# A change to a kernel

A Trainium2 kernel in raw Bass. Each change is traced through the code before it is run; then its result is given, and at the end why.

## The inputs

The reference program's inputs, by name, type and shape:

~~~text
L0_attn_a_hidden_states: float32 [2, 512, 512]
L0_attn_a_q_codes: int32 [512, 4096]
L0_attn_a_q_scales: float32 [4, 4096]
L0_attn_a_k_codes: int32 [512, 1024]
L0_attn_a_k_scales: float32 [4, 1024]
L0_attn_a_v_codes: int32 [512, 1024]
L0_attn_a_v_scales: float32 [4, 1024]
L0_attn_a_o_codes: int32 [4096, 512]
L0_attn_a_o_scales: float32 [32, 512]
L0_attn_b_Wq: float32 [512, 512]
L0_attn_b_Wk: float32 [512, 128]
L0_attn_b_Wv: float32 [512, 128]
L0_attn_b_Wo: float32 [512, 512]
L0_ffn_gate_w: float32 [8, 512]
L0_ffn_lora_A: float32 [8, 64, 512]
L0_ffn_lora_B: float32 [8, 512, 64]
~~~

## The kernel

This version passes the check below. Parts that the changes do not touch are left out, as marked.

~~~python
from contextlib import ExitStack
import numpy as np
import concourse.bass as bass
from concourse import mybir
F32 = mybir.dt.float32
F16 = mybir.dt.float16
BF16 = mybir.dt.bfloat16
I32 = mybir.dt.int32
U32 = mybir.dt.uint32
ALU = mybir.AluOpType
ACT = mybir.ActivationFunctionType
AX = mybir.AxisListType.X
P = 128
B, S, D = 2, 512, 512
TOK = B * S
NT = TOK // P
# ... lines 17 to 19 left out
A_HEADS, KV_HEADS, A_HD = 32, 8, 128
# ... lines 21 to 25 left out
X_UP = 2.0 ** 10
W_UP = 2.0 ** 10
PROJ_DN = 2.0 ** -18
PROJ_DN_B = 2.0 ** -15
P_UP = 2.0 ** 15
MASKED = -1e30
S_OFF = [0, P, 3 * P, 6 * P]
TRI = 10 * P
S_BANK = [(0, 0), (1, 0), (0, P), (2, 0)]
S_ORDER = (0, 2, 1, 3)
S_PLACE = {0: 0, 2: 1, 1: 2, 3: 3}
BANK_PLACES = ((0, 2), (2, 3), (3, 4))
P_BLOCKS = 20
P_STEP = 6
HI_AT = [15, 10, 5, 0]
LO_AT = [4, 3, 2, 1]
LO_STEP = 5
A_ORDER = (3, 0, 2, 1)
# ... lines 44 to 65 stand in the diff
HALF = NT // 2
GATE_BANK = [5, 7]
MT_BANK = [2, 0]
CTX_BANK = 5
B_PT_BANK = [[3, 4, 7], [3, 6, 7]]
LOTS = (("lora_a", "gate", "lora_b"), ("b_q", "b_kv", "b_o"))
WEIGHTS = LOTS[0] + LOTS[1]
W_COLS = {"lora_a": KT * EXPERTS * RANK, "lora_b": KT * D, "b_q": KT * D, "b_kv": KT * 2 * KV_HEADS * B_HD,
# ... lines 74 to 92 stand in the diff
    ctx = ExitStack()
    with ctx:
        def sb(name, shape, dt):
            return ctx.enter_context(nc.sbuf_tensor(name, shape, dt))
        def sem(name):
            return ctx.enter_context(nc.semaphore(name))
        bank = [ctx.enter_context(nc.psum_tensor(f"bank{i}", [P, 512], F32)) for i in range(8)]
        x = sb("x", [P, NT, D], F32)
        xt_hi = sb("xt_hi", [P, KT, TOK], F16)
        xt_lo = sb("xt_lo", [P, KT, TOK], F16)
        xn = sb("xn", [P, 2, D], F32)
        ident = sb("ident", [P, P], F32)
        ident_h = sb("ident_h", [P, P], F16)
        ident_b = sb("ident_b", [P, P], BF16)
        mask_f = sb("mask_f", [P, P], F32)
        mask_b = sb("mask_b", [P, P], BF16)
        cos_b = sb("cos_b", [P, ST, B_HD // 2], F32)
        sin_b = sb("sin_b", [P, ST, 2, B_HD // 2], F32)
# ... lines 111 to 166 left out
        rt2 = sa("rt2", [P, 2, S], F32)
# ... lines 168 to 176 left out
        raw = {"lora_a": qcode_f.rearrange("p g n -> p (g n)"), "lora_b": qscale[:].rearrange("p g n -> p (g n)"),
# ... lines 178 to 239 left out
        q_w, kv_w, o_w = sem("q_w"), sem("kv_w"), sem("o_w")
        proj_ps, proj_read, rot_ready, rothi_done, rot_done, vhi_done = (sem(n) for n in (
            "proj_ps", "proj_read", "rot_ready", "rothi_done", "rot_done", "vhi_done"))
# ... lines 243 to 245 left out
        ctx_ps, ctxhi_done, ctx_done, o_ps, o_added = (sem(n) for n in (
            "ctx_ps", "ctxhi_done", "ctx_done", "o_ps", "o_added"))
# ... lines 248 to 316 left out
        def _(pool):
# ... lines 318 to 335 left out
            def deq_kv(j, i, n):
                pool.wait_ge(kv_code, j + 1)
                pool.wait_ge(d_wscale["kv"], 32 * j + 32)
                flat = lambda a: a[:, i].rearrange("p g n -> p (g n)")
                dequant(n, flat(kvcode_f), flat(kvscale), flat(wkv_hi), flat(wkv_lo)).then_inc(kv_w, 1)
            def deq_q(j, h, n):
                pool.wait_ge(q_code, j + 1)
                pool.wait_ge(d_wscale["q"], 16 * j + 16)
                c = slice(h * P, (h + 1) * P)
                dequant(n, qcode_f[:, :, c], qscale[:, :, c], wq_hi[:, :, c], wq_lo[:, :, c]).then_inc(q_w, 1)
            def deq_o(j, half, g, n):
                pool.wait_ge(o_code, j + 1)
                pool.wait_ge(d_wscale["o"], 16 * j + 16)
                dequant(n, ocode_f[:, g], oscale[:, g], wo_hi[:, half, g], wo_lo[:, half, g]).then_inc(o_w, 1)
            def rope_add(j, name):
                u = ROT_OF[PROJ_AT[name]]
                pool.wait_ge(proj_read, 12 * j + PROJ_AT[name] + 1)
                pool.tensor_tensor(rt1[:, u % 2], rt1[:, u % 2], rt2[:, u % 2], ALU.add).then_inc(rot_ready, 1)
            def rope_lo(j, name):
                u = ROT_OF[PROJ_AT[name]]
                kind, i = name
                hi, lo = (k_hi, k_lo) if kind == "k" else (q_hi, q_lo)
                pool.wait_ge(rothi_done, 10 * j + u + 1)
# ... lines 359 to 399 stand in the diff
            ln_rsqrt(0, ST + 1)
            deq_q(0, 0, 1)
            ln_rsqrt(0, ST + 2)
# ... lines 403 to 408 stand in the diff
                group(2 * i + 2, 0, False)
            group(KV_HEADS - 1, 1, True)
            def largest(lot):
                c = slice(lot * 3, lot * 3 + 3)
                pool.wait_ge(amaxw_done[lot], 3)
                pool.partition_all_reduce(pow_w[:, c], amax_w[:, c], P, bass.bass_isa.ReduceOp.max
                                          ).then_inc(redw[lot], 1)
            def w_low(n, part, parts):
                pool.wait_ge(whi_done, WEIGHTS.index(n) + 1)
                w = W_COLS[n] // parts
                c = slice(part * w, (part + 1) * w)
                pool.tensor_tensor(w_lo[n][:, c], raw[n][:, c], w_hi[n][:, c], ALU.subtract).then_inc(wlo_done, 1)
            largest(0)
            for t in range(ST):
                ln_rsqrt(1, t)
            w_low("lora_a", 0, 1)
            w_low("gate", 0, 1)
# ... lines 426 to 442 left out
            w_low("lora_b", 0, 1)
# ... lines 444 to 490 left out
        def _(act):
# ... lines 492 to 511 left out
            def rope_hi(j, name):
                u = ROT_OF[PROJ_AT[name]]
                kind, i = name
                act.wait_ge(rot_ready, 10 * j + u + 1)
                act.activation((k_hi if kind == "k" else q_hi)[:, i], rt1[:, u % 2], ACT.Copy).then_inc(rothi_done, 1)
# ... lines 517 to 547 left out
            def probs_high(j, s, first=False):
                act.wait_ge(rden_done, 8 * j + s + 1)
                if not (first and s < 2):
                    act.wait_ge(d_turned[s % 2], 64 * j + 16 * (s // 2))
                for c, i in enumerate(A_ORDER):
                    act.activation(p_row[:, s % 2, HI_AT[i]:HI_AT[i] + P_STEP * i + 1:P_STEP], turned_back(i, s),
                                   ACT.Copy, scale=rden[:, s % 2, c:c + 1]).then_inc(phi_done, 1)
            def ctx_high(j, kind, s):
                act.wait_ge(ctx_ps, 8 * j + s + 1)
                act.activation(ctx_hi[:, s], bank[ring_bank(kind, s)][:], ACT.Copy, scale=1.0 / P_UP
                               ).then_inc(ctxhi_done, 1)
            def next_kv_q(j, last):
                act.wait_ge(kv_w, 2 * j + 2)
                act.wait_ge(q_w, 4 * j + 4)
                if last:
                    for n in LOTS[0]:
                        act.dma_start(raw[n], t_in[n]).then_inc(d_raw[0], 16)
                    return
                for n in ("q", "kv"):
                    load_codes(act, n, j + 1)
                    load_scales(act, n, j + 1)
            def next_o(j, last):
                act.wait_ge(o_w, 4 * j + 4)
                if last:
                    for n in LOTS[1]:
                        act.dma_start(raw[n], t_in[n]).then_inc(d_raw[1], 16)
                    return
# ... lines 575 to 626 stand in the diff
            group(KV_HEADS - 1, False, True)
            ctx_high(KV_HEADS - 1, "cc", 6)
            ctx_high(KV_HEADS - 1, "cc", 7)
            def w_scale(n):
                i = WEIGHTS.index(n)
                act.wait_ge(invw_done[i // 3], 1)
                act.activation(raw[n], raw[n], ACT.Copy, scale=inv_w[:, i:i + 1]).then_inc(w_scaled, 1)
            def w_high(n):
                act.wait_ge(w_scaled, WEIGHTS.index(n) + 1)
                act.activation(w_hi[n][:], raw[n], ACT.Copy).then_inc(whi_done, 1)
            for n in LOTS[0]:
                w_scale(n)
                w_high(n)
            beside = [(w, n) for n in LOTS[1] for w in (w_scale, w_high)]
            def m_high(m, src_scale):
                act.wait_ge(mt_ps, m + 1)
                act.activation(mt_hi[:, m % 2], bank[MT_BANK[m % 2]][:],
# ... lines 644 to 691 left out
            def k_out(t):
# ... lines 693 to 698 left out
                for e in range(2):
                    for f in range(2):
                        last = act.activation(
                            kt[f * h:(f + 1) * h, :, e, f, ts],
                            bank[t_bank(5 * t + 4)][e * h:(e + 1) * h].rearrange("p (c n) -> p c n", c=4), ACT.Copy)
                last.then_inc(bt_act, 1)
# ... lines 705 to 732 left out
        @block.tensor
        def _(pe):
            def three(out_ap, a_hi, a_lo, b_hi, b_lo, k, n, stop=True):
                pe.matmul(out_ap, a_hi, b_hi, start=(k == 0), stop=False)
                pe.matmul(out_ap, a_hi, b_lo, start=False, stop=False)
                return pe.matmul(out_ap, a_lo, b_hi, start=False, stop=(stop and k == n - 1))
            def ln_t(c, t):
                i = NT * c + t
                pe.wait_ge(xn_ready, i + 1)
                if i >= 2:
                    pe.wait_ge(xt_done, i - 1)
                for k in range(KT):
                    mm = pe.transpose(bank[LN_BANK[c][t % 2]][:, k * P:(k + 1) * P],
                                      xn[:, t % 2, k * P:(k + 1) * P], ident[:])
                mm.then_inc(xt_ps, 1)
            pe.wait_ge(d_const, 16 * N_CONST)
            for t in range(NT):
# ... lines 750 to 770 stand in the diff
                    pe.wait_ge(kv_w, 2 * j + 1)
# ... lines 772 to 779 stand in the diff
                        c0 = (b * ST + t) * P
                        for g in range(KT):
                            mm = three(o_ap[:, t * P:(t + 1) * P], xt_hi[:, g, c0:c0 + P], xt_lo[:, g, c0:c0 + P],
                                       wkv_hi[:, 1, g], wkv_lo[:, 1, g], g, KT)
                else:
                    for g in range(KT):
                        hd = slice(s % GROUP * P, (s % GROUP + 1) * P)
                        a_hi, a_lo = ((wkv_hi[:, 0, g], wkv_lo[:, 0, g]) if kind == "k" else
                                      (wq_hi[:, g, hd], wq_lo[:, g, hd]))
                        mm = three(o_ap[:], a_hi, a_lo, xt_hi[:, g, cols], xt_lo[:, g, cols], g, KT)
                mm.then_inc(proj_ps, 1)
            def scores(j, s, first):
                b = s // GROUP
                n = 8 * j + s
                if s == 0:
                    pe.wait_ge(rot_done, 10 * j + ROT_OF[PROJ_AT["k", 0]] + 1)
                if s == 4:
                    pe.wait_ge(rot_done, 10 * j + ROT_OF[PROJ_AT["k", 1]] + 1)
                pe.wait_ge(rot_done, 10 * j + ROT_OF[PROJ_AT["q", s]] + 1)
                for i in A_ORDER:
                    bk, o = a_bank(i, s)
                    w = (i + 1) * P
                    if i == 3 and not (first and s < 2):
                        pe.wait_ge(plo_done, 4 * (n - 2) + 1)
                    if i == 0 and not (first and s == 0):
                        pe.wait_ge(exp_done, 4 * (n - 1) + 3)
                    if i == 1 and not (first and s == 0):
                        pe.wait_ge(rsum_down, n)
                    o_ap = bank[bk][:, o:o + w]
                    qs = slice(i * P, (i + 1) * P)
                    pe.matmul(o_ap, q_hi[:, s, qs], k_hi[:, b, 0:w], start=True, stop=False)
                    pe.matmul(o_ap, q_hi[:, s, qs], k_lo[:, b, 0:w], start=False, stop=False)
                    pe.matmul(o_ap, q_lo[:, s, qs], k_hi[:, b, 0:w], start=False, stop=False)
# ... lines 813 to 823 stand in the diff
                    n = ST - kt
                    o_ap = o_bank[:, kt * P:S]
                    hi_at, lo_at = 15 - LO_STEP * kt, ST - kt
                    hi = p_turned[:, s % 2, hi_at:hi_at + n]
                    lo = p_turned[:, s % 2, lo_at:lo_at + LO_STEP * (n - 1) + 1:LO_STEP]
                    vs = slice(kt * P, (kt + 1) * P)
                    pe.matmul(o_ap, v_hi[:, b, vs], hi, start=(kt == 0), stop=False)
# ... lines 831 to 839 stand in the diff
                ts = slice((t % ST) * P, (t % ST + 1) * P)
                for hh in range(GROUP):
# ... lines 842 to 899 stand in the diff
                    pe.wait_ge(mt_done, m - 1)
                bk = bank[MT_BANK[m % 2]]
                for k in range(KT):
                    mm = pe.transpose(bk[:, k * P:(k + 1) * P], src[:, k * P:(k + 1) * P], ident[:])
                mm.then_inc(mt_ps, 1)
            def second(m, name):
                wh = w_hi[name][:].rearrange("p (k n) -> p k n", k=KT)
                wl = w_lo[name][:].rearrange("p (k n) -> p k n", k=KT)
                pe.wait_ge(mt_done, m + 1)
                if m >= 2:
                    pe.wait_ge(y_added, m - 1)
                for k in range(KT):
                    ks = slice(k * P, (k + 1) * P)
                    mm = three(bank[6 + m % 2][:], mt_hi[:, m % 2, ks], mt_lo[:, m % 2, ks], wh[:, k], wl[:, k], k, KT)
                mm.then_inc(y_ps, 1)
            def wide(out_ap, t, name, n):
                wh = w_hi[name][:].rearrange("p (k n) -> p k n", k=KT)
# ... lines 917 to 921 left out
            def experts(ph):
# ... lines 923 to 942 left out
                for t in range(NT):
                    if t + 1 < NT:
                        turn(m0 + t + 1, hs[:, (t + 1) % 2], hs_done, f0 + t + 2)
                    elif ph == 0:
                        ln_t(2, 0)
                        ln_t(2, 1)
                    second(m0 + t, "lora_b")
# ... lines 950 to 1013 left out
            def b_transposes(n, i, i2, first, awaited):
# ... lines 1015 to 1018 left out
                for kt in (0, 1, 3, 2):
                    if kt > i:
                        continue
# ... lines 1022 to 1043 left out
            def b_group(j, first):
                for s in range(1 if first else 0, 8):
# ... lines 1046 to 1051 left out
                    elif not first:
# ... lines 1053 to 1070 left out
        def _(dve):
# ... lines 1072 to 1126 left out
            def first_q(i):
# ... lines 1128 to 1133 left out
                dve.tensor_tensor(wq_lo[:, :, c], qcode_f[:, :, c], wq_hi[:, :, c], ALU.subtract).then_inc(q_w, 1)
# ... lines 1135 to 1144 left out
                if t + 2 < NT:
                    ln_stats(0, t + 2)
                ln_lo(0, t)
                if t == ST:
                    first_q(0)
                if t + 2 < NT:
                    ln_norm(0, t + 2)
            first_q(1)
            dve.tensor_tensor(c_score[:, 0:1], pow_q[:, 0:1], pow_q[:, 1:2], ALU.mult).then_inc(chain, 1)
            dve.tensor_tensor(c_out[:], pow_q[:, 2:3], pow_q[:, 3:4], ALU.mult).then_inc(chain, 1)
            dve.wait_ge(chain, 5)
            k_a = float(A_HD ** -0.5) / 16.0
            dve.tensor_scalar(c_score[:, 1:2], c_score[:, 0:1], -k_a, None, ALU.mult).then_inc(chain, 1)
            dve.tensor_scalar(c_out[:], c_out[:], 1.0 / (4.0 * W_UP), None, ALU.mult).then_inc(chain, 1)
            dve.wait_ge(chain, 7)
            dve.tensor_scalar(c_score[:, 0:1], c_score[:, 0:1], k_a, None, ALU.mult).then_inc(chain, 1)
            def rope(j, name):
# ... lines 1162 to 1168 stand in the diff
                dve.tensor_tensor(rt2[0:h, u % 2], ps[h:P], sin_a[h:P], ALU.mult)
                dve.tensor_tensor(rt2[h:P, u % 2], ps[0:h], sin_a[0:h], ALU.mult)
                dve.tensor_tensor(rt1[:, u % 2], ps[:], cos_a[:], ALU.mult).then_inc(proj_read, 1)
            def v_low(j, b):
                dve.wait_ge(vhi_done, 2 * j + b + 1)
                dve.scalar_tensor_tensor(out=v_lo[:, b], in0=bank[ring_bank("v", b)][:], scalar=PROJ_DN,
                                         in1=v_hi[:, b], op0=ALU.mult, op1=ALU.subtract).then_inc(proj_read, 1)
            def a_max(j, s):
                n = 8 * j + s
                for c, i in enumerate(A_ORDER):
                    bk, o = a_bank(i, s)
                    if i != 2:
                        dve.wait_ge(s_ps, 3 * n + {3: 1, 0: 2, 1: 3}[i])
                    dve.tensor_reduce(smax[:, s % 2, c:c + 1], bank[bk][:, o:o + (i + 1) * P], AX,
                                      ALU.max).then_inc(smax_done, 1)
            def row_max(n, i2, ps, own):
                for bk, (c0, c1) in enumerate(BANK_PLACES):
# ... lines 1186 to 1197 left out
            def row_factors(j, s):
                n = 8 * j + s
                dve.wait_ge(exp_done, 4 * n + 4)
                dve.tensor_scalar(rsum[:, s % 2], bank[3][:, SUMS_AT:SUMS_AT + ST], 1.0 / P_UP, None, ALU.mult
                                  ).then_inc(rsum_down, 1)
                dve.wait_ge(rsum_down, n + 1)
                dve.reciprocal(rden[:, s % 2], rsum[:, s % 2]).then_inc(rden_done, 1)
            def probs_low(j, s):
                n = 8 * j + s
                for c, i in enumerate(A_ORDER):
                    dve.wait_ge(phi_done, 4 * n + c + 1)
                    dve.scalar_tensor_tensor(out=p_row[:, s % 2, LO_AT[i]:LO_AT[i] + P_STEP * i + 1:P_STEP],
                                             in0=turned_back(i, s), scalar=rden[:, s % 2, c:c + 1],
                                             in1=p_row[:, s % 2, HI_AT[i]:HI_AT[i] + P_STEP * i + 1:P_STEP],
                                             op0=ALU.mult, op1=ALU.subtract).then_inc(plo_done, 1)
            def ctx_low(j, kind, s):
                dve.wait_ge(ctxhi_done, 8 * j + s + 1)
                dve.scalar_tensor_tensor(out=ctx_lo[:, s], in0=bank[ring_bank(kind, s)][:], scalar=1.0 / P_UP,
                                         in1=ctx_hi[:, s], op0=ALU.mult, op1=ALU.subtract).then_inc(ctx_done, 1)
            def o_add(j, kind, t, last=False):
                dve.wait_ge(o_ps, NT * j + t + 1)
                dve.scalar_tensor_tensor(out=x[:, t], in0=bank[ring_bank(kind, t)][:], scalar=c_out[:, 0:1],
                                         in1=x[:, t], op0=ALU.mult, op1=ALU.add).then_inc(o_added, 1)
                if last:
                    dve.wait_ge(o_added, NT * j + t + 1)
                    ln_stats(1, t)
            def w_largest(n):
                i = WEIGHTS.index(n)
                dve.wait_ge(d_raw[i // 3], 48)
                dve.tensor_reduce(amax_w[:, i:i + 1], raw[n], AX, ALU.max,
                                  apply_absolute_value=True).then_inc(amaxw_done[i // 3], 1)
            def w_factors(lot):
                power_of_two(pow_w, inv_w, slice(3 * lot, 3 * lot + 3), redw[lot], invw_done[lot])
                p = {n: pow_w[:, i:i + 1] for i, n in enumerate(WEIGHTS)}
                if lot == 0:
                    dve.tensor_tensor(c_ffn[:], p["lora_a"], p["lora_b"], ALU.mult).then_inc(chain, 1)
                    dve.tensor_scalar(c_gate[:], p["gate"], 1.0 / (X_UP * W_UP), None, ALU.mult).then_inc(chain, 1)
                    dve.wait_ge(chain, 10)
                    dve.tensor_scalar(c_ffn[:], c_ffn[:], 1.0 / (32.0 * W_UP), None, ALU.mult).then_inc(chain, 1)
                    return
                k_b = float(B_HD ** -0.5) / 1024.0
                dve.tensor_tensor(c_score_b[:, 0:1], p["b_q"], p["b_kv"], ALU.mult).then_inc(chain, 1)
                dve.tensor_tensor(c_out_b[:], p["b_kv"], p["b_o"], ALU.mult).then_inc(chain, 1)
                dve.wait_ge(chain, 13)
                dve.tensor_scalar(c_out_b[:], c_out_b[:], 1.0 / (32.0 * W_UP), None, ALU.mult).then_inc(chain, 1)
                dve.tensor_scalar(c_score_b[:, 1:2], c_score_b[:, 0:1], -k_b, None, ALU.mult).then_inc(chain, 1)
# ... lines 1244 to 1314 stand in the diff
            group(KV_HEADS - 1, False, True)
            ctx_low(KV_HEADS - 1, "cc", 6)
            ctx_low(KV_HEADS - 1, "cc", 7)
            for t in range(ST - 1, NT):
                if t == NT - 2:
                    ln_norm(1, 0)
                    ln_norm(1, 1)
                o_add(KV_HEADS - 1, "oo", t, True)
            steps = [0]
            def step(ins):
                ins.then_inc(gate_step, 1)
                steps[0] += 1
                dve.wait_ge(gate_step, steps[0])
            pair = [P, HALF, TOP_K]
            all_e = [P, HALF, TOP_K, EXPERTS]
            def gate_choice(ph, h):
                ts = slice(h * HALF, (h + 1) * HALF)
# ... lines 1332 to 1335 left out
                for t in tiles:
                    last = dve.max(top[:, t], lg[:, t])
                step(last)
                dve.tensor_tensor(dif[:, ts], top[:, ts, 0:TOP_K], top[:, ts, 0:1].broadcast_to(pair),
                                  ALU.subtract).then_inc(dif_done, 1)
                for t in tiles:
                    last = dve.max_index(topi[:, t], top[:, t], lg[:, t])
                step(last)
# ... lines 1344 to 1378 left out
            def experts(ph, after):
# ... lines 1380 to 1382 left out
                for t in range(NT):
# ... lines 1384 to 1387 left out
                    if ph == 0 and 1 <= t < 4:
                        w_largest(LOTS[1][t - 1])
# ... lines 1390 to 1475 left out
            def b_group(j, first):
                for s in range(8):
# ... lines 1478 to 1487 left out
                    elif not first:
# ... lines 1489 to 1492 left out
            last = 8 * KV_HEADS - 1
            b_low(last, 1, False)
            b_low_piece(last, 1, 1)
            for s in (6, 7):
                b_rden(last - 7 + s, s % 2, False)
# ... lines 1498 to 1523 left out
def kernel(**inputs):
# ... lines 1525 to 1537 left out
    lora_a, lora_b = a["L0_ffn_lora_A"], a["L0_ffn_lora_B"]
    arrays = {
# ... lines 1540 to 1545 left out
        "lora_b": tiles(lora_b.transpose(0, 2, 1).reshape(EXPERTS * RANK, D)),
# ... lines 1547 to 1553 left out
    t_in = {n[3:]: nc.dram_tensor(n, v.shape, mybir.dt.from_np(v.dtype), kind="ExternalInput").ap()
            for n, v in arrays.items()}
    out = nc.dram_tensor("out", (B, S, D), F32, kind="ExternalOutput").ap()
# ... lines 1557 to 1559 left out
~~~

## The check

Each version is built for the chip and then run in the instruction-level simulator with its race detector on. The run must end, and the outputs must be finite and agree with the reference within bounds. A version can fail by a data race, a semaphore race, a deadlock, NaN or inf, wrong values, a read of memory that it has not written, or a refusal by the build. The simulator fills memory that was never written with NaN and refuses most reads of bytes that still belong to an earlier tile.

## Change 1, to the kernel above

~~~diff
--- before.py
+++ after.py
@@ -44,22 +44,22 @@
 A_TILE = {3: 0, 0: 1, 2: 2, 1: 3}
 A_BANK = {0: (2, 0), 2: (2, P), 1: (3, 0)}
 SUMS_AT = 2 * P
-PROJ = [("k", 0), ("q", 0), ("q", 1), ("q", 2), ("q", 3), ("v", 0), ("k", 1), ("q", 4), ("q", 5), ("v", 1), ("q", 6),
+PROJ = [("k", 0), ("q", 0), ("q", 1), ("q", 2), ("q", 3), ("v", 0), ("k", 1), ("q", 4), ("q", 5), ("q", 6), ("v", 1),
         ("q", 7)]
 PROJ_AT = {name: i for i, name in enumerate(PROJ)}
 V_AT = [PROJ_AT["v", b] for b in range(B)]
 ROT_AT = [i for i, (n, _) in enumerate(PROJ) if n != "v"]
 ROT_OF = {idx: u for u, idx in enumerate(ROT_AT)}
 RING_BANKS = (4, 5, 6, 7)
-RING = [("k", 0), ("q", 0),
-        ("cc", 6), ("q", 1), ("q", 2), ("oo", 3),
-        ("cc", 7), ("q", 3), ("v", 0),
-        ("c", 0), ("k", 1), ("oo", 4),
-        ("c", 1), ("q", 4), ("oo", 5), ("oo", 6),
-        ("c", 2), ("q", 5), ("oo", 7), ("v", 1),
-        ("c", 3), ("q", 6), ("q", 7),
-        ("c", 4), ("o", 0), ("o", 1),
-        ("c", 5), ("o", 2)]
+AHEAD = [("k", 0), ("q", 0), ("q", 1)]
+RING = [("q", 2), ("cc", 6), ("oo", 3),
+        ("q", 3), ("cc", 7), ("v", 0),
+        ("k", 1), ("q", 4), ("c", 0), ("oo", 4),
+        ("q", 5), ("c", 1), ("oo", 5), ("oo", 6),
+        ("q", 6), ("c", 2), ("oo", 7), ("v", 1),
+        ("q", 7), ("c", 3), ("n", ("k", 0)),
+        ("n", ("q", 0)), ("c", 4), ("o", 0), ("o", 1),
+        ("n", ("q", 1)), ("c", 5), ("o", 2)]
 assert len(RING) == 28
 T_OFF = {0: 0, 1: S, 3: S + 3 * P, 2: 2 * S}
 LN_BANK = [(0, 1), (2, 3), (3, 4), (3, 4)]
@@ -74,19 +74,29 @@
           "b_o": KT * D, "gate": KT * EXPERTS}
 QUANT = ("q", "k", "v", "o")
 QUANT_COLS = {"q": P, "k": P // 4, "v": P // 4, "o": P}
+def ring_place(kind, k):
+    return RING.index(("n", (kind, k)) if (kind, k) in AHEAD else (kind, k))
 def ring_bank(kind, k):
-    return RING_BANKS[RING.index((kind, k)) % 4]
-def ring_holder(kind, k, first=False, tail=False):
-    i = RING.index((kind, k)) - 4
-    while True:
-        back = 1 if i < 0 else 0
-        if first and back:
-            return None
-        held = RING[i % 28]
-        if (first and held[0] in ("cc", "oo")) or (tail and not back and held[0] not in ("cc", "oo")):
-            i -= 4
-            continue
-        return held[0], held[1], back
+    return RING_BANKS[ring_place(kind, k) % 4]
+def ring_holder(kind, k, place):
+    i = ring_place(kind, k) - 4
+    while i >= -28:
+        held, back = RING[i % 28], i < 0
+        before = held[0] in ("cc", "oo")
+        if place == "start":
+            there = not back and held[0] == "n"
+        elif place == "first":
+            there = held[0] == "n" if back else not before
+        elif place == "last":
+            there = back or held[0] != "n"
+        elif place == "tail":
+            there = held[0] != "n" if back else before
+        else:
+            there = True
+        if there:
+            return held[0], held[1], int(back)
+        i -= 4
+    return None
 def t_bank(unit):
     return (2, 7)[unit % 2]
 def build(nc, t_in, out):
@@ -359,41 +369,48 @@
                 pool.tensor_tensor(lo[:, i], rt1[:, u % 2], hi[:, i], ALU.subtract).then_inc(rot_done, 1)
             def group(j, half, last):
                 n0 = 10 * j + FIRST
-                rope_add(j, ("k", 0))
-                rope_add(j, ("q", 0))
-                rope_lo(j, ("k", 0))
-                rope_lo(j, ("q", 0))
-                rope_add(j, ("q", 1))
+                rope_add(j, ("q", 2))
                 deq_o(j, half, 0, n0)
-                rope_lo(j, ("q", 1))
-                rope_add(j, ("q", 2))
-                deq_o(j, half, 1, n0 + 1)
                 rope_lo(j, ("q", 2))
                 rope_add(j, ("q", 3))
-                deq_o(j, half, 2, n0 + 2)
+                deq_o(j, half, 1, n0 + 1)
                 rope_lo(j, ("q", 3))
                 rope_add(j, ("k", 1))
-                deq_o(j, half, 3, n0 + 3)
+                deq_o(j, half, 2, n0 + 2)
                 rope_lo(j, ("k", 1))
                 rope_add(j, ("q", 4))
-                if not last:
-                    deq_kv(j + 1, 0, n0 + 4)
+                deq_o(j, half, 3, n0 + 3)
                 rope_lo(j, ("q", 4))
                 rope_add(j, ("q", 5))
                 if not last:
-                    deq_q(j + 1, 0, n0 + 5)
+                    deq_kv(j + 1, 0, n0 + 4)
                 rope_lo(j, ("q", 5))
                 rope_add(j, ("q", 6))
                 if not last:
-                    deq_q(j + 1, 1, n0 + 6)
+                    deq_q(j + 1, 0, n0 + 5)
                 rope_lo(j, ("q", 6))
                 rope_add(j, ("q", 7))
                 if not last:
-                    deq_q(j + 1, 2, n0 + 7)
+                    deq_q(j + 1, 1, n0 + 6)
                 rope_lo(j, ("q", 7))
-                if not last:
-                    deq_q(j + 1, 3, n0 + 8)
-                    deq_kv(j + 1, 1, n0 + 9)
+                if last:
+                    return
+                deq_q(j + 1, 2, n0 + 7)
+                rope_add(j + 1, ("k", 0))
+                rope_add(j + 1, ("q", 0))
+                rope_lo(j + 1, ("k", 0))
+                rope_lo(j + 1, ("q", 0))
+                deq_q(j + 1, 3, n0 + 8)
+                rope_add(j + 1, ("q", 1))
+                deq_kv(j + 1, 1, n0 + 9)
+                rope_lo(j + 1, ("q", 1))
+            def start():
+                rope_add(0, ("k", 0))
+                rope_add(0, ("q", 0))
+                rope_lo(0, ("k", 0))
+                rope_lo(0, ("q", 0))
+                rope_add(0, ("q", 1))
+                rope_lo(0, ("q", 1))
             FIRST = 4
             deq_kv(0, 0, 0)
             ln_rsqrt(0, ST)
@@ -403,6 +420,7 @@
             ln_rsqrt(0, ST + 3)
             deq_q(0, 1, 2)
             deq_kv(0, 1, 3)
+            start()
             group(0, 0, False)
             with pool.Fori(0, KV_HEADS // 2 - 1) as i:
                 group(2 * i + 1, 1, False)
@@ -575,52 +593,55 @@
                 load_codes(act, "o", j + 1)
                 load_scales(act, "o", j + 1)
             def group(j, first, last):
-                rope_hi(j, ("k", 0))
-                rope_hi(j, ("q", 0))
                 a_exps(j, 0)
                 if not first:
                     ctx_high(j - 1, "cc", 6)
                 probs_high(j, 0, first)
-                rope_hi(j, ("q", 1))
+                rope_hi(j, ("q", 2))
                 next_kv_q(j, last)
                 a_exps(j, 1)
                 if not first:
                     ctx_high(j - 1, "cc", 7)
-                rope_hi(j, ("q", 2))
                 probs_high(j, 1, first)
+                rope_hi(j, ("q", 3))
                 v_high(j, 0)
-                rope_hi(j, ("q", 3))
                 a_exps(j, 2)
+                probs_high(j, 2)
+                rope_hi(j, ("k", 1))
                 ctx_high(j, "c", 0)
-                probs_high(j, 2)
                 if not last:
                     codes(j, kvcode, kvcode_f, d_code["kv"], 32 * (j + 1) + 32, kv_code)
-                rope_hi(j, ("k", 1))
                 a_exps(j, 3)
+                rope_hi(j, ("q", 4))
                 ctx_high(j, "c", 1)
                 probs_high(j, 3)
-                rope_hi(j, ("q", 4))
+                rope_hi(j, ("q", 5))
                 if not last:
                     codes(j, qcode, qcode_f, d_code["q"], 16 * (j + 1) + 16, q_code)
-                next_o(j, last)
                 a_exps(j, 4)
                 ctx_high(j, "c", 2)
                 probs_high(j, 4)
+                rope_hi(j, ("q", 6))
+                next_o(j, last)
                 v_high(j, 1)
-                rope_hi(j, ("q", 5))
                 a_exps(j, 5)
                 ctx_high(j, "c", 3)
                 probs_high(j, 5)
-                rope_hi(j, ("q", 6))
+                rope_hi(j, ("q", 7))
                 a_exps(j, 6)
                 ctx_high(j, "c", 4)
                 probs_high(j, 6)
-                rope_hi(j, ("q", 7))
                 if not last:
+                    rope_hi(j + 1, ("k", 0))
+                    rope_hi(j + 1, ("q", 0))
                     codes(j, ocode, ocode_f, d_code["o"], 16 * (j + 1) + 16, o_code)
                 a_exps(j, 7)
                 ctx_high(j, "c", 5)
                 probs_high(j, 7)
+                if not last:
+                    rope_hi(j + 1, ("q", 1))
+            for name in AHEAD:
+                rope_hi(0, name)
             group(0, True, False)
             with act.Fori(1, KV_HEADS - 1) as j:
                 group(j, False, False)
@@ -750,21 +771,22 @@
                 ln_t(0, t)
             pe.wait_ge(chain, 3)
             pe.wait_ge(xt_done, ST)
-            def ring_wait(j, kind, k, first=False, tail=False):
-                held = ring_holder(kind, k, first, tail)
+            def ring_wait(j, kind, k, place):
+                held = ring_holder(kind, k, place)
                 if held is None:
                     return
                 name, i, back = held
-                group_of = j - back - (name in ("cc", "oo"))
                 if name in ("c", "cc"):
-                    pe.wait_ge(ctx_done, 8 * group_of + i + 1)
+                    pe.wait_ge(ctx_done, 8 * (j - back - (name == "cc")) + i + 1)
                 elif name in ("o", "oo"):
-                    pe.wait_ge(o_added, NT * group_of + i + 1)
+                    pe.wait_ge(o_added, NT * (j - back - (name == "oo")) + i + 1)
+                elif name == "n":
+                    pe.wait_ge(proj_read, 12 * (j - back + 1) + PROJ_AT[i] + 1)
                 else:
-                    pe.wait_ge(proj_read, 12 * group_of + PROJ_AT[name, i] + 1)
-            def project(j, kind, s, first):
+                    pe.wait_ge(proj_read, 12 * (j - back) + PROJ_AT[name, i] + 1)
+            def project(j, kind, s, place):
                 o_ap = bank[ring_bank(kind, s)]
-                ring_wait(j, kind, s, first)
+                ring_wait(-1 if place == "start" else j - ((kind, s) in AHEAD), kind, s, place)
                 b = s if kind != "q" else s // GROUP
                 cols = slice(b * S, (b + 1) * S)
                 if (kind, s) == ("k", 0):
@@ -772,8 +794,8 @@
                 if (kind, s) == ("v", 0):
                     pe.wait_ge(kv_w, 2 * j + 2)
                 if kind == "q" and b == 0:
-                    pe.wait_ge(q_w, 4 * j + (4 if first else s + 1))
-                if (kind, s) == ("q", 0) and first:
+                    pe.wait_ge(q_w, 4 * j + (4 if place == "start" else s + 1))
+                if (kind, s) == ("q", 0) and place == "start":
                     pe.wait_ge(xt_done, NT)
                 if kind == "v":
                     for t in range(ST):
@@ -813,11 +835,11 @@
                     mm = pe.matmul(bank[bk][:, o + w - P:o + w], ident_b[:], mask_b[:], start=False, stop=True)
                     if i != 0:
                         mm.then_inc(s_ps, 1)
-            def a_pv(j, kind, s, ring_j, first=False, tail=False):
+            def a_pv(j, kind, s, ring_j, place):
                 b = s // GROUP
                 if s % GROUP == 0:
                     pe.wait_ge(proj_read, 12 * j + V_AT[b] + 1)
-                ring_wait(ring_j, kind, s, first, tail)
+                ring_wait(ring_j, kind, s, place)
                 pe.wait_ge(d_turned[s % 2], 64 * j + 16 * (s // 2) + 16)
                 o_bank = bank[ring_bank(kind, s)]
                 for kt in range(ST):
@@ -831,9 +853,9 @@
                     pe.matmul(o_ap, v_hi[:, b, vs], lo, start=False, stop=False)
                     mm = pe.matmul(o_ap, v_lo[:, b, vs], hi, start=False, stop=(kt == ST - 1))
                 mm.then_inc(ctx_ps, 1)
-            def a_out(j, half, kind, t, ring_j, first=False, tail=False):
+            def a_out(j, half, kind, t, ring_j, place):
                 b = t // ST
-                ring_wait(ring_j, kind, t, first, tail)
+                ring_wait(ring_j, kind, t, place)
                 if t == 0:
                     pe.wait_ge(o_w, 4 * j + 4)
                 pe.wait_ge(ctx_done, 8 * j + GROUP * (b + 1))
@@ -842,58 +864,63 @@
                     mm = three(bank[ring_bank(kind, t)][:], ctx_hi[:, b * GROUP + hh, ts],
                                ctx_lo[:, b * GROUP + hh, ts], wo_hi[:, half, hh], wo_lo[:, half, hh], hh, GROUP)
                 mm.then_inc(o_ps, 1)
-            def group(j, half, first):
-                project(j, "k", 0, first)
-                project(j, "q", 0, first)
+            def group(j, half, place):
+                first, last = place == "first", place == "last"
                 scores(j, 0, first)
+                project(j, "q", 2, place)
                 if not first:
-                    a_pv(j - 1, "cc", 6, j)
-                project(j, "q", 1, first)
-                project(j, "q", 2, first)
+                    a_pv(j - 1, "cc", 6, j, place)
+                    a_out(j - 1, 1 - half, "oo", 3, j, place)
+                scores(j, 1, first)
+                project(j, "q", 3, place)
                 if not first:
-                    a_out(j - 1, 1 - half, "oo", 3, j)
-                scores(j, 1, first)
+                    a_pv(j - 1, "cc", 7, j, place)
+                project(j, "v", 0, place)
+                scores(j, 2, first)
+                project(j, "k", 1, place)
+                project(j, "q", 4, place)
+                a_pv(j, "c", 0, j, place)
                 if not first:
-                    a_pv(j - 1, "cc", 7, j)
-                project(j, "q", 3, first)
-                project(j, "v", 0, first)
-                scores(j, 2, first)
-                a_pv(j, "c", 0, j, first)
-                project(j, "k", 1, first)
+                    a_out(j - 1, 1 - half, "oo", 4, j, place)
+                scores(j, 3, first)
+                project(j, "q", 5, place)
+                a_pv(j, "c", 1, j, place)
                 if not first:
-                    a_out(j - 1, 1 - half, "oo", 4, j)
-                scores(j, 3, first)
-                a_pv(j, "c", 1, j, first)
-                project(j, "q", 4, first)
+                    a_out(j - 1, 1 - half, "oo", 5, j, place)
+                    a_out(j - 1, 1 - half, "oo", 6, j, place)
+                scores(j, 4, first)
+                project(j, "q", 6, place)
+                a_pv(j, "c", 2, j, place)
                 if not first:
-                    a_out(j - 1, 1 - half, "oo", 5, j)
-                    a_out(j - 1, 1 - half, "oo", 6, j)
-                scores(j, 4, first)
-                a_pv(j, "c", 2, j, first)
-                project(j, "q", 5, first)
-                if not first:
-                    a_out(j - 1, 1 - half, "oo", 7, j)
-                project(j, "v", 1, first)
+                    a_out(j - 1, 1 - half, "oo", 7, j, place)
+                project(j, "v", 1, place)
                 scores(j, 5, first)
-                a_pv(j, "c", 3, j, first)
-                project(j, "q", 6, first)
-                project(j, "q", 7, first)
+                project(j, "q", 7, place)
+                a_pv(j, "c", 3, j, place)
+                if not last:
+                    project(j + 1, "k", 0, place)
                 scores(j, 6, first)
-                a_pv(j, "c", 4, j, first)
-                a_out(j, half, "o", 0, j, first)
-                a_out(j, half, "o", 1, j, first)
+                if not last:
+                    project(j + 1, "q", 0, place)
+                a_pv(j, "c", 4, j, place)
+                a_out(j, half, "o", 0, j, place)
+                a_out(j, half, "o", 1, j, place)
                 scores(j, 7, first)
-                a_pv(j, "c", 5, j, first)
-                a_out(j, half, "o", 2, j, first)
-            group(0, 0, True)
+                if not last:
+                    project(j + 1, "q", 1, place)
+                a_pv(j, "c", 5, j, place)
+                a_out(j, half, "o", 2, j, place)
+            for kind, s in AHEAD:
+                project(0, kind, s, "start")
+            group(0, 0, "first")
             with pe.Fori(0, KV_HEADS // 2 - 1) as i:
-                group(2 * i + 1, 1, False)
-                group(2 * i + 2, 0, False)
-            group(KV_HEADS - 1, 1, False)
-            a_pv(KV_HEADS - 1, "cc", 6, KV_HEADS, tail=True)
-            a_pv(KV_HEADS - 1, "cc", 7, KV_HEADS, tail=True)
+                group(2 * i + 1, 1, "middle")
+                group(2 * i + 2, 0, "middle")
+            group(KV_HEADS - 1, 1, "last")
+            a_pv(KV_HEADS - 1, "cc", 6, KV_HEADS, "tail")
+            a_pv(KV_HEADS - 1, "cc", 7, KV_HEADS, "tail")
             for t in range(ST - 1, NT):
-                a_out(KV_HEADS - 1, 1, "oo", t, KV_HEADS, tail=True)
+                a_out(KV_HEADS - 1, 1, "oo", t, KV_HEADS, "tail")
             def turn(m, src, ready, count):
                 pe.wait_ge(ready, count)
                 if m >= 2:
@@ -1162,7 +1189,7 @@
                 idx = PROJ_AT[name]
                 u = ROT_OF[idx]
                 dve.wait_ge(proj_ps, 12 * j + idx + 1)
-                if u >= 2:
+                if u >= 2 or not (isinstance(j, int) and j == 0):
                     dve.wait_ge(rot_done, 10 * j + u - 1)
                 h = P // 2
                 ps = bank[ring_bank(*name)]
@@ -1244,71 +1271,75 @@
                 dve.wait_ge(chain, 15)
                 dve.tensor_scalar(c_score_b[:, 0:1], c_score_b[:, 0:1], k_b, None, ALU.mult).then_inc(chain, 1)
             def group(j, first, last):
-                rope(j, ("k", 0))
-                rope(j, ("q", 0))
                 a_max(j, 0)
-                rope(j, ("q", 1))
+                rope(j, ("q", 2))
+                row_factors(j, 0)
+                probs_low(j, 0)
                 if not first:
                     ctx_low(j - 1, "cc", 6)
-                row_factors(j, 0)
-                probs_low(j, 0)
-                rope(j, ("q", 2))
+                a_max(j, 1)
                 if not first:
                     o_add(j - 1, "oo", 3)
-                a_max(j, 1)
-                if not first:
-                    ctx_low(j - 1, "cc", 7)
                 rope(j, ("q", 3))
                 row_factors(j, 1)
                 probs_low(j, 1)
+                if not first:
+                    ctx_low(j - 1, "cc", 7)
+                a_max(j, 2)
                 v_low(j, 0)
-                a_max(j, 2)
-                ctx_low(j, "c", 0)
                 rope(j, ("k", 1))
                 row_factors(j, 2)
                 probs_low(j, 2)
+                rope(j, ("q", 4))
+                ctx_low(j, "c", 0)
+                a_max(j, 3)
                 if not first:
                     o_add(j - 1, "oo", 4)
-                a_max(j, 3)
-                ctx_low(j, "c", 1)
-                rope(j, ("q", 4))
+                rope(j, ("q", 5))
                 row_factors(j, 3)
                 probs_low(j, 3)
-                if not first:
-                    o_add(j - 1, "oo", 5)
-                    o_add(j - 1, "oo", 6)
+                ctx_low(j, "c", 1)
                 if last:
                     w_largest("lora_a")
                     w_largest("gate")
                 a_max(j, 4)
-                ctx_low(j, "c", 2)
-                rope(j, ("q", 5))
+                if not first:
+                    o_add(j - 1, "oo", 5)
+                    o_add(j - 1, "oo", 6)
+                rope(j, ("q", 6))
                 row_factors(j, 4)
                 probs_low(j, 4)
+                ctx_low(j, "c", 2)
+                if last:
+                    w_largest("lora_b")
+                a_max(j, 5)
                 if not first:
                     o_add(j - 1, "oo", 7)
                 v_low(j, 1)
-                if last:
-                    w_largest("lora_b")
-                a_max(j, 5)
-                ctx_low(j, "c", 3)
-                rope(j, ("q", 6))
+                rope(j, ("q", 7))
                 row_factors(j, 5)
                 probs_low(j, 5)
-                rope(j, ("q", 7))
+                ctx_low(j, "c", 3)
                 a_max(j, 6)
-                ctx_low(j, "c", 4)
-                o_add(j, "o", 0, last)
+                if not last:
+                    rope(j + 1, ("k", 0))
+                    rope(j + 1, ("q", 0))
                 row_factors(j, 6)
                 probs_low(j, 6)
+                ctx_low(j, "c", 4)
+                a_max(j, 7)
+                o_add(j, "o", 0, last)
                 o_add(j, "o", 1, last)
-                a_max(j, 7)
-                ctx_low(j, "c", 5)
                 if last:
                     w_factors(0)
+                else:
+                    rope(j + 1, ("q", 1))
                 row_factors(j, 7)
                 probs_low(j, 7)
+                ctx_low(j, "c", 5)
                 o_add(j, "o", 2, last)
+            for name in AHEAD:
+                rope(0, name)
             group(0, True, False)
             with dve.Fori(1, KV_HEADS - 1) as j:
                 group(j, False, False)
~~~

### Trace

1. Hunks in order.
- Constants: `PROJ` swaps v1 and q6. `RING` becomes 28 new places; `AHEAD` names k0, q0, q1, held as `("n", …)`.
- `ring_place`, `ring_bank`, and `ring_holder`, which takes `place`, over banks 4-7.
- Pool `group` and `start()`: order of `rope_add`, `rope_lo`, `deq_*`; rt1, q/k lo, weights; `rot_ready`, `rot_done`, `q_w`, `kv_w`, `o_w`.
- Act `group`: order of `rope_hi`, `ctx_high`, `v_high`, `codes`, `next_o`.
- PE `ring_wait`, `project`, `a_pv`, `a_out`, `group`, tail calls.
- DVE `rope` wait widened to u = 0, 1; `group` reordered.

2. Do the in-order counters agree? PE projects k0 q0 q1 ahead, then q2 q3 v0 k1 q4 q5 q6 v1 q7. That is `PROJ` with indices 0 to 11. DVE reads q2, q3, v0, k1, q4, q5, q6, v1, q7, then k0, q0, q1 of j+1, in the same order. `ROT_OF` is k0 0, q0 1, q1 2, q2 3, q3 4, k1 5, q4 6, q5 7, q6 8, q7 9; Pool and Act follow it. The ctx order is cc6, cc7, c0..c5 on PE, Act and DVE; o order is o0..o2, then oo3..oo7. Every threshold names its own item.

3. Ring by index: 0 q2, 1 cc6, 2 oo3, 3 q3, 4 cc7, 5 v0, 6 k1, 7 q4, 8 c0, 9 oo4, 10 q5, 11 c1, 12 oo5, 13 oo6, 14 q6, 15 c2, 16 oo7, 17 v1, 18 q7, 19 c3, 20 n-k0, 21 n-q0, 22 c4, 23 o0, 24 o1, 25 n-q1, 26 c5, 27 o2. PE issues exactly in this order. q0 and q1 share bank 5.

4. Start: k0 and q0 find no holder. q1 (25) finds 21 with back 0; `ring_wait(-1, …)` gives `12 * (-1 - 0 + 1) + 1 + 1` = 2, q0's read. Correct.

5. First group: q2 steps from -4 (o1, refused) to -8, n-k0: proj_read 1. v0 steps over cc6 to -3, n-q1: 3. q3 and k1 find none, since banks 7 and 6 are unused. c0 passes cc7 and reaches q2: 4. v1 passes oo6 and oo4 and reaches v0: 6. n-k0 passes oo7 and oo5 and reaches c0: ctx_done 1. n-q0 waits v1: 11. o1 waits n-k0: 13. n-q1 waits n-q0: 14.

6. Middle j: q2 waits o1 of j-1, cc6 waits n-q1: `12 * (j - 1 + 1) + 3`. oo3 waits c5 of j-1; q3 waits o2; v0 waits cc6 at 8(j-1)+7; k1 waits oo3 at NT(j-1)+4; n-k0 waits oo7. For AHEAD names `j - ((kind, s) in AHEAD)` brings j+1 back to j. All name the true last user of the bank.

7. Last and tail: o1 passes the absent n-k0 and reaches oo7. In the tail, cc6 passes -3 and -7 and reaches v1 at 12·7+11 = 95. cc7 passes q2 and reaches o1 at back 1. oo4 passes v0 to cc6, whose wait is 8·7+7. oo5 passes c0 to cc7; oo6 follows oo4; oo7 follows oo5. Correct.

8. Does rt1 get overwritten early? `if u >= 2 or not (isinstance(j, int) and j == 0)`: k0 of j+1 waits 10(j+1)-1, q6's `rope_lo`, the previous holder of slot 0. q0 waits 10(j+1), q7's. q1 waits k0's. Only group 0's first two skip. Closed.

9. Are q_hi, k_hi overwritten while scores still read them? `rope_hi(j + 1, ("k", 0))` sits after `probs_high(j, 6)`, which waits `rden_done` at 8j+7; that derives from scores(j, 6), later on PE than scores(j, 3), the last reader of k_hi[:, 0]. The Trainium skill says matmuls complete in program order. q0 and q1 were read by scores 0 and 1. Pool's lo writes wait `rothi_done`. Closed.

10. Do the weight rewrites wait for their last readers? `deq_kv(j + 1, 0, …)` follows `rope_add(j, ("q", 5))`, index 8, past k1 at 6. `deq_q(j + 1, 0)` follows q6 (9), past q4 (7). `deq_q(j + 1, 1)` follows q7 (11), past q5; parts 2 and 3 and `deq_kv(j + 1, 1)` come later, past q6, q7 and v1 (10). `deq_o(j, half, 0)` follows q2 of j, which PE issues after oo7 of j-2, the last user of that half. The dequant numbers n0..n0+9 keep their order. Closed.

11. Can the reordering deadlock? n-k0 needs `kv_w` 2(j+1)+1, supplied after `rope_add` of q5. n-q0 and n-q1 need `q_w` parts 0 and 1, supplied after q6 and q7 are read. None depends on scores 6 or 7.
- DVE `rope(j + 1, q0)` precedes `row_factors(j, 6)` and needs rot_done of q7: Act `rope_hi(q7)` precedes `a_exps(j, 6)`, and Pool reaches `rope_lo(q7)` after `deq_q(j + 1, 1)`, whose codes Act made before `a_exps(j, 4)`.
- DVE `rope(j + 1, q1)` precedes `row_factors(j, 7)` and needs rot_done of k0: its `rope_hi` precedes `a_exps(j, 7)`.
- Early in j: DVE waits for cc6 before `a_max(j, 1)`, and PE issues cc6 before scores 1. k1 needs oo3's add, done after `a_max(j, 1)` and before scores 2's maxima. oo6 needs oo4's add, after `a_max(j, 3)`; n-k0 needs oo7's add, after `a_max(j, 5)`.
- Act's `next_kv_q(j)` needs `deq_kv(j, 1)`, at the end of Pool's previous group, before `rope_lo(j, q1)`; nothing there waits for Act's group j.
- In `start()`, k0's lo precedes q1's add, matching DVE's wait rot_done 1.
No cycle.

12. ctx_hi and v_hi: `ctx_high(j, "c", 0)` follows PE's c0, after oo3, the last reader of heads 0-3; c4 follows oo7. `v_high(j, 1)` follows `ctx_high` of cc7, the last user of v_hi[:, 1]. Closed.

13. The loads move: `next_o` still waits `o_w` 4j+4 and precedes `codes(j, ocode, …)`; `next_kv_q` precedes both other `codes`. In the last group `w_factors(0)` waits for Pool's `largest(0)`, which needs `rope_lo(q7)`, and lora_b's maximum, both earlier on their queues. Closed.

14. A changed ending: banks 4 and 5 now end with oo7 and oo6, while `GATE_BANK = [5, 7]` is unchanged. DVE issues `ln_norm(1, 0)` before `o_add` of t = 6. Could the gate reach bank 5 first? The gate's lines are left out. The printed DVE tail holds no `ln_lo` inside the loop, and VectorE is FIFO by the Trainium skill, so a gate that waits for xt_lo would be ordered after both adds. This stays a residual risk, not a found fault. `LN_BANK[1]` is (2, 3), outside the ring.

15. No printed line yields a fault. The riskiest new access is the early `rope_hi(j + 1, …)` over k_hi and q_hi, closed by `act.wait_ge(rden_done, 8 * j + s + 1)` at s = 6; the unseen gate order in step 14 is the remaining doubt. The forecast is a pass.

Verdict before the run: it passes the check (chance of passing: 82 in 100).

### Result

The version passed the check.

## Why change 1 passed

A near version failed with a data race:

~~~text
RaceCondition: Single-core race (core 0)
WRITE(rt2) without proper synchronization with prior op READ(rt2) which is Pool instruction #68, but this WRITE is only synchronized with Pool instructions through #67.
Prior Instruction I-413 :  PL TensorTensor wait:S[proj_read]>=12 out=[dt.float32@rt1_set+512:[[1024, 128], [1, 512]]] in=[dt.float32@rt1_set+512:[[1024, 128], [1, 512]], dt.float32@rt2_set+512:[[1024, 128], [1, 512]]] op=AluOpType.add  update:S[rot_ready]++1
[cut]
~~~

From that version to this one:

~~~diff
--- before.py
+++ after.py
@@ -1190,5 +1190,5 @@
                 u = ROT_OF[idx]
                 dve.wait_ge(proj_ps, 12 * j + idx + 1)
-                if u >= 2:
+                if u >= 2 or not (isinstance(j, int) and j == 0):
                     dve.wait_ge(rot_done, 10 * j + u - 1)
                 h = P // 2
~~~

`rope` reuses two slots of `rt1` and `rt2`. The change moves `rope(j + 1, ("q", 0))` ahead of `a_max(j, 7)`, so it rewrites slot 1 while Pool may still be using it for q7 of group j. The line that keeps it right is `if u >= 2 or not (isinstance(j, int) and j == 0)`. For q0 of group 1 it gives `rot_done` 10·1 + 1 − 1 = 10, which is q7's `rope_lo`.

The near version kept `if u >= 2`, so k0 and q0 (u = 0 and 1) never waited for `rot_done`. Its message names a Pool add with `S[proj_read]>=12` on `rt1_set+512`. That is q7 of group 0 (index 11, u = 9, slot 1), and the DVE write of `rt2` is ordered only through the Pool instruction before it. The writer is likely q0 of group 1. k0's slot was still covered: `a_max(j, 6)` waits for scores 6, which wait for q6's `rot_done`.

In the old kernel both ropes opened the next group, after `a_max(j, 7)`; scores 7 wait for q7's `rot_done`, which protected slot 1. The rule comes from the code and the message: a slot's reuse must wait for its last reader on the other engine.

The trace in hindsight. The forecast was right. Step 8 decided it: k0 of j+1 waits 10(j+1) − 1 = 10j + 9, q6's low part, and q0 waits 10(j+1), q7's; the near version shows that the second wait is needed. The trace did not say that k0 was already covered through scores 6. The recount of steps 5 to 7, such as 12·7 + 10 + 1 = 95 in the tail, agrees with the code. Step 14 rested on left-out gate lines; the pass settles that doubt for the simulator only, and a run on a chip is not shown.

To carry over. When work on a two-slot buffer is moved ahead into the previous group, check that the first uses of each slot wait for that group's last readers, since a guard on the position within a group may have relied on the old order.
